# A change to a kernel

A Trainium2 kernel in raw Bass. Each change is traced through the code before it is run; then its result is given, and at the end why.

## The inputs

From the reference program:

~~~python
kernel_name = 'mk_decoder_preln_d1_seqx_r4_597c94'
~~~

The reference program's inputs, by name, type and shape:

~~~text
x: float32 [16, 256, 256]
ctx_1024: float32 [16, 256, 256]
mask_BxS2_bf0: bool [16, 256]
L0_attn_W_qk: float32 [256, 256]
L0_attn_W_v: float32 [256, 256]
L0_attn_alibi_slope: float32 [1]
L0_xattn_wq: float32 [256, 256]
L0_xattn_wk: float32 [256, 256]
L0_xattn_wv: float32 [256, 256]
L0_xattn_wfc: float32 [256, 256]
L0_ffn_w_gate: float32 [256, 8]
L0_ffn_w_gate_up: float32 [8, 256, 2048]
L0_ffn_w_down: float32 [8, 1024, 256]
~~~

## The kernel

This version passes the check below. Parts that the changes do not touch are left out, as marked.

~~~python
from contextlib import ExitStack
import numpy as np
import concourse.bass as bass
from concourse import mybir
F32 = mybir.dt.float32
F16 = mybir.dt.float16
U32 = mybir.dt.uint32
I32 = mybir.dt.int32
U8 = mybir.dt.uint8
ALU = mybir.AluOpType
ACT = mybir.ActivationFunctionType
AX = mybir.AxisListType
B, S, D = 16, 256, 256
P = 128
NT = S // P
NC = D // P
H, HD = 16, 16
HJ = H // 2
E, F, TOPK = 8, 1024, 2
EPS_LN, EPS_GATE = 1e-5, 1e-9
SCALE = float(D) ** -0.5
# ... lines 22 to 41 left out
ROW, GATE = range(2)
FC = F // P
# ... lines 44 to 49 stand in the diff
GU_CHUNKS = 2 * F * NC // CHUNK
def decoder_layer(nc, x, ctx_t_in, mask, mask_t_in, w_qk, w_v, slope, wq, wk, wv, wfc, w_gate, w_gu, w_down, out):
    with ExitStack() as stack:
        def sb(name, shape, dt=F32):
            return stack.enter_context(nc.sbuf_tensor(name, shape, dt))
        attention = ExitStack()
        def ab(name, shape, dt=F32):
            return attention.enter_context(nc.sbuf_tensor(name, shape, dt))
# ... lines 58 to 64 left out
        normed = nc.dram_tensor("normed", [B * S + SLOT, D], F32, kind="Internal").ap()
        gu_split = nc.dram_tensor("gu_split", [E, P, 2, NC * 2 * F], F16, kind="Internal").ap()
        down_split = nc.dram_tensor("down_split", [E, P, 2, FC * D], F16, kind="Internal").ap()
        mask_rows = nc.dram_tensor("mask_rows", [B, S], F16, kind="Internal").ap()
        ident = sb("ident", [P, P])
        tri = sb("tri", [P, P], F16)
        ones = sb("ones", [P, P], F16)
        half_neg = sb("half_neg", [P, NT])
        iota_e = sb("iota_e", [P, E])
        ids = sb("ids", [P, B, NT, TOPK])
        slope_sb = sb("slope_sb", [P, 1])
        mask_u8 = sb("mask_u8", [B, S], U8)
        mask_t8 = sb("mask_t8", [P, NT, B], U8)
        mask_h = sb("mask_h", [B, S], F16)
        mask_bias = sb("mask_bias", [P, NT, B])
        wg_sb = sb("wg_sb", [P, NC, E])
        WQK, WK, WV1, WQ, WV2, WFC = range(6)
        HI, LO = 0, 1
        x_res = sb("x_res", [P, B * NT, D])
        stats = sb("stats", [P, NT, 6])
        stats2 = sb("stats2", [P, NT, 6])
        moments = sb("moments", [P, 2, NT, 2])
# ... lines 87 to 91 left out
        nmax = sb("nmax", [P, NT, 2, HJ])
        nmax_t = sb("nmax_t", [H, S], F16)
        rden = sb("rden", [P, NT, HJ // 2, 4])
# ... lines 95 to 111 left out
        chosen = sb("chosen", [P, NT, E], F16)
# ... lines 113 to 140 left out
        slot_entry = sb("slot_entry", [P, TABLE, 2])
        row_i = sb("row_i", [P, STREAMS], U32)
# ... lines 143 to 160 stand in the diff
        v1 = ab("v1", [P, NT, D])
        s1 = ab("s1", [P, P + S])
        p1 = ab("p1", [P, P + S])
# ... lines 164 to 170 stand in the diff
        k_lo = ab("k_lo", [P, NC, S], F16)
        w_split = ab("w_split", [P, 6, 2, NC, D], F16)
        Q_ROWS, MASK_ROW, MAX_ROW = 2 * HD, 6 * HD, 6 * HD + 1
# ... lines 174 to 180 stand in the diff
        o_nt = ab("o_nt", [P, NC, S])
        xn3 = ab("xn3", [P, 2, NT, D])
        xn3_t = ab("xn3_t", [P, NC, S])
        attention.close()
        wgu_sb, wd_sb = [], []
        for j in range(STREAMS):
            wgu_sb.append(sb(f"wgu_sb{j}", [P, 2, NC * 2 * F], F16))
            wd_sb.append(sb(f"wd_sb{j}", [P, 2, FC * D], F16))
        rows = sb("rows", [P, STREAMS, D])
        GAP = 2720
        sb("under_wfc", [P, GAP], U8)
        rows_hi = sb("rows_hi", [P, 2, NC, SLOT], F16)
        rows_lo = sb("rows_lo", [P, 2, NC, SLOT], F16)
        silu_g = sb("silu_g", [P, 2, 2 * SLOT])
        act_t = sb("act_t", [P, 2, 2 * SLOT])
        act_hi = sb("act_hi", [P, FP, 2 * SLOT], F16)
        act_lo = sb("act_lo", [P, FP, 2 * SLOT], F16)
        y_sb = sb("y_sb", [P, STREAMS, D])
        s_ring = [bank(f"s_ring{i}") for i in range(2)]
        t_ring = [bank(f"t_ring{i}") for i in range(2)]
        pv = bank("pv")
# ... lines 202 to 207 stand in the diff
            return t_ring[1] if isinstance(n, int) and n == 1 else front[1]
        def bank_v(n):
# ... lines 210 to 217 left out
        w_hi = sem("w_hi")
        w_lo = sem("w_lo")
        mask_set = sem("mask_set")
        rows_set = sem("rows_set")
# ... lines 222 to 224 left out
        xnt_ps, xnt_sb, xnt_lo, q1_ps, q1_sb, v1_ps, v1_sb = map(
            sem, "xnt_ps xnt_sb xnt_lo q1_ps q1_sb v1_ps v1_sb".split())
        sc_ps, s1_step, nmax1_sb, p1_sb, rsum1_sb = map(sem, "sc_ps s1_step nmax1_sb p1_sb rsum1_sb".split())
        p1t_ps, p1t_sb, at_ps, x1_sb = map(sem, "p1t_ps p1t_sb at_ps x1_sb".split())
        xn2t_ps, xn2t_sb, xn2t_lo, ctxt_sb, ctxt_lo = map(sem, "xn2t_ps xn2t_sb xn2t_lo ctxt_sb ctxt_lo".split())
        q_ps, qhi_sb, qlo_sb, k_ps, khi_sb, klo_sb = map(sem, "q_ps qhi_sb qlo_sb k_ps khi_sb klo_sb".split())
        v2_ps, v2_sb = sem("v2_ps"), sem("v2_sb")
# ... lines 232 to 235 left out
        st_ps, exp_sb, pv_ps, o_sb = map(sem, "st_ps exp_sb pv_ps o_sb".split())
        oq_ps, on_step, on_sb, ont_ps, ont_sb, ont_lo = map(sem, "oq_ps on_step on_sb ont_ps ont_sb ont_lo".split())
# ... lines 238 to 245 left out
        piece_hi, piece_split, piece_out = map(sem, "piece_hi piece_split piece_out".split())
# ... lines 247 to 270 left out
        def _(sp):
            def load_x(b, p):
                sp.dma_start(x_in[:, p], x[b].rearrange("(t p) d -> p t d", p=P)).then_inc(x_loaded[p], 16)
            def load_ctx(b, p):
                sp.dma_start(ctx_in[:, p], ctx_t_in[b].rearrange("(c p) q -> p c q", p=P)).then_inc(ctx_loaded[p], 16)
            def load_weight(i, w):
                sp.dma_start(w_raw[:, i], w.rearrange("(c p) n -> p c n", p=P)).then_inc(raw_loaded[i], 16)
# ... lines 278 to 288 left out
            sp.dma_start(mask_u8[:], mask).then_inc(consts_loaded, 16)
            sp.dma_start(mask_t8[:], mask_t_in.rearrange("(t p) b -> p t b", p=P)).then_inc(consts_loaded, 16)
            sp.dma_start(wg_sb[:], w_gate.rearrange("(c p) n -> p c n", p=P)).then_inc(gate_loaded, 16)
            load_weight(WFC, wfc)
# ... lines 293 to 296 left out
            def store_normed(c, p):
                sp.wait_ge(ln3_done, c + 1)
                sp.dma_start(normed[bass.ds(c * S, S)].rearrange("(t p) d -> p t d", p=P), xn3[:, p]
# ... lines 300 to 306 stand in the diff
                        src = w_gu[bass.ds(k, 1), q // 2 * P:(q // 2 + 1) * P, q % 2 * CHUNK:(q % 2 + 1) * CHUNK
                                   ].rearrange("e p n -> p (e n)")
                        sp.dma_start(w_piece[:, p, i], src).then_inc(piece_in[p], 16)
                    else:
                        r = (q - GU_CHUNKS) * 4
                        src = w_down[bass.ds(k, 1), r * P:(r + 4) * P].rearrange("e (c p) n -> p (e c) n", p=P)
                        sp.dma_start(w_piece[:, p, i].rearrange("p (c n) -> p c n", c=4), src).then_inc(piece_in[p], 16)
            def store_pieces(b, k, p):
                sp.wait_ge(piece_split, CHUNKS * b + CHUNKS)
                for i in range(CHUNKS):
                    q = p * CHUNKS + i
                    if q < GU_CHUNKS:
                        to = gu_split[bass.ds(k, 1), :, :, q * CHUNK:(q + 1) * CHUNK]
                    else:
                        to = down_split[bass.ds(k, 1), :, :, (q - GU_CHUNKS) * CHUNK:(q - GU_CHUNKS + 1) * CHUNK]
                    sp.dma_start(to.rearrange("e p a n -> p (e a) n"), w_halves[:, i]).then_inc(piece_out, 16)
            load_pieces(0, 0, 0)
            sp.wait_ge(q_zeroed, 1)
            for p in range(2):
                sp.wait_ge(k_zeroed, p + 1)
                sp.dma_start(q_stack[MASK_ROW:MASK_ROW + 1, p], row_const[0:HJ, 0]).then_inc(rows_set, 16)
                for r in range(2):
                    sp.dma_start(k_stack[MAX_ROW + r:MAX_ROW + r + 1, p, r], row_const[0:HJ, 1]).then_inc(rows_set, 16)
            sp.wait_ge(mask_rows_set, 1)
            sp.dma_start(mask_rows, mask_h[:]).then_inc(rows_set, 16)
# ... lines 332 to 351 left out
            def stack_k_hi(n, p):
                sp.wait_ge(khi_sb, n + 1)
                k_rows(k_hi, 0, p)
                k_rows(k_hi, Q_ROWS, p)
            def stack_k_lo(n, p):
                sp.wait_ge(klo_sb, n + 1)
                k_rows(k_lo, 2 * Q_ROWS, p)
# ... lines 359 to 365 left out
            def stack_max(s, p):
                sp.wait_ge(nmt_sb, s + 1)
# ... lines 368 to 374 stand in the diff
                sp.dma_start(wgu_sb[j][:], gu_split[bass.ds(e, 1)].rearrange("e p a n -> p (e a) n"), cond=cond
                             ).then_inc(wgu_in[j], 16)
# ... lines 377 to 429 left out
            sp.wait_ge(piece_out, 16 * CHUNKS * B)
            first = expert(0)
# ... lines 432 to 438 left out
            for j in range(1, STREAMS):
                if j == 2:
                    sp.wait_ge(x1_sb, B)
                    sp.wait_ge(xn2t_lo, B)
                    sp.wait_ge(ctxt_lo, B)
# ... lines 444 to 475 left out
        def _(pool):
# ... lines 477 to 540 left out
            def scatter(c, p, u):
                scatter_first(c, p, u)
                for i in range(1, NT * TOPK):
# ... lines 544 to 579 stand in the diff
                    rsqrt_norm1(b + 3)
# ... lines 581 to 587 stand in the diff
                if n:
                    f_norm1(b + 3, 1 - p)
# ... lines 590 to 593 left out
                pool.wait_ge(fill_step, 3)
                nc.gpsimd.dma_start(entries.rearrange("(p j) w -> p j w", p=P), fill[:]).then_inc(scattered[1], FILL)
# ... lines 596 to 617 stand in the diff
            first_fronts()
            iteration(0, 0, 0, False, True, True, True, True, False)
# ... lines 620 to 716 left out
        def _(act):
            def copy(to, frm):
                return nc.scalar.activation(to, frm, ACT.Copy)
            def as_chunks(bank_):
                return bank_[:].rearrange("p (c n) -> p c n", c=NC)
            act.wait_ge(ones_set, 1)
            for p in range(2):
                nc.scalar.activation(k_stack[:, p].rearrange("p r j q -> p (r j q)").bitcast(F32),
                                     ones[:, 0:1].to_broadcast([P, HJ * S]), ACT.Copy, scale=0.0).then_inc(k_zeroed, 1)
            def weight_hi(i):
                act.wait_ge(raw_loaded[i], 16)
                nc.scalar.activation(w_split[:, i, HI], w_raw[:, i], ACT.Copy, scale=PSCALE).then_inc(w_hi, 1)
            weight_hi(WQK)
            def f_xnt(n):
                act.wait_ge(xnt_ps, n + 1)
                nc.scalar.activation(xn_t[:], as_chunks(bank_a(n)), ACT.Copy, scale=XSCALE)
                nc.scalar.activation(xn_h[:, HI], as_chunks(bank_a(n)), ACT.Copy, scale=XSCALE).then_inc(xnt_sb, 1)
            def f_q1(n):
                act.wait_ge(q1_ps, n + 1)
                nc.scalar.activation(q1_t[:], as_chunks(bank_a(n)), ACT.Copy, scale=UNSCALE).then_inc(q1_sb, 1)
            def f_v1(n):
                act.wait_ge(v1_ps, n + 1)
                nc.scalar.activation(v1[:], as_chunks(bank_b(n)), ACT.Copy, scale=UNSCALE).then_inc(v1_sb, 1)
# ... lines 740 to 744 left out
            def f_probs_t(n):
                act.wait_ge(p1t_ps, n + 1)
                copy(p1_t[:], bank_a(n)[:, 0:3 * P].rearrange("p (b q) -> p b q", b=3)).then_inc(p1t_sb, 1)
            def f_xn2t(n):
                act.wait_ge(xn2t_ps, n + 1)
                nc.scalar.activation(xn2_t[:], as_chunks(bank_a(n)), ACT.Copy, scale=XSCALE)
                nc.scalar.activation(xn2_h[:, HI], as_chunks(bank_a(n)), ACT.Copy, scale=XSCALE).then_inc(xn2t_sb, 1)
            def f_ctxt(n, p, u):
# ... lines 753 to 760 stand in the diff
                    act.wait_ge(q_stacked[q], 16 * Q_STACKS * u)
                nc.scalar.activation(q_hi[:], as_chunks(bank_b(n)), ACT.Copy, scale=HSCALE * UNSCALE).then_inc(qhi_sb, 1)
            def f_k(n, q, u):
# ... lines 764 to 787 stand in the diff
                copy(o_t[:, p, jp], pv[:, 0:S]).then_inc(o_sb, 1)
            def t_ont(c):
                act.wait_ge(ont_ps, c + 1)
                nc.scalar.activation(o_nt[:], as_chunks(tail), ACT.Copy, scale=XSCALE)
                nc.scalar.activation(o_nh[:, HI], as_chunks(tail), ACT.Copy, scale=XSCALE).then_inc(ont_sb, 1)
            def t_xn3t(c):
                act.wait_ge(xn3t_ps, c + 1)
                copy(xn3_t[:], as_chunks(tail)).then_inc(xn3t_sb, 1)
            def t_gate(c):
                act.wait_ge(logits_sb, c + 1)
# ... lines 798 to 810 stand in the diff
                    f_xnt(b + 2)
                if t:
# ... lines 813 to 829 left out
                if f:
                    f_v1(b + 2)
                    f_probs_t(b + 2)
# ... lines 833 to 924 left out
            def rows_round(s, p):
                act.wait_ge(rt_ps, s + 1)
                nc.scalar.activation(rows_hi[:, p], rows_bank[:, 0:D].rearrange("p (c n) -> p c n", c=NC), ACT.Copy,
                                     scale=RSCALE).then_inc(rhi_sb, 1)
# ... lines 929 to 950 left out
            def slot(s, j, ahead):
                first = isinstance(s, int) and s == 0
                for f in range(FP):
# ... lines 954 to 956 left out
                    nc.scalar.activation(silu_g[:, f % 2], gu_ring[f][:, 0:2 * SLOT], ACT.Silu,
                                         scale=1 / (WSCALE * RSCALE)).then_inc(silu_sb, 1)
# ... lines 959 to 996 left out
        def _(vec):
# ... lines 998 to 1028 left out
            def f_scores(n):
# ... lines 1030 to 1032 left out
                nc.vector.scalar_tensor_tensor(s1[:], bank_a(n)[:, 0:P + S], SCALE / XSCALE, alibi[:], ALU.mult, ALU.add
# ... lines 1034 to 1042 left out
            def f_attn(n, p):
                vec.wait_ge(at_ps, n + 1)
                vec.wait_ge(rsum1_sb, n + 1)
                for t in range(NT):
                    o = nc.vector.scalar_tensor_tensor(
                        x_res[:, bass.ds(n * NT + t, 1)].rearrange("p a d -> p (a d)"),
                        bank_b(n)[:, t * D:(t + 1) * D], rsum1[:, t:t + 1], x_in[:, p, t], ALU.mult, ALU.add)
# ... lines 1050 to 1059 left out
            def f_q(n):
                vec.wait_ge(qhi_sb, n + 1)
                nc.vector.scalar_tensor_tensor(q_lo[:], bank_b(n)[:].rearrange("p (c n) -> p c n", c=NC),
# ... lines 1063 to 1069 stand in the diff
                    vec.wait_ge(s_ps, 16 * s + n + 1)
                    nc.vector.tensor_reduce(nmax[:, n // HJ, :, n % HJ],
                                            s_ring[n % 2][:].rearrange("p (r k) -> p r k", r=2),
                                            AX.X, ALU.max, negate=True).then_inc(smax, 1)
            def query_major(bank_):
                return bank_[:].rearrange("p (j c w) -> p j c w", j=HJ // 2, w=32)
            def t_recip(c, qt, bank_):
                vec.wait_ge(oq_ps, 2 * c + qt + 1)
                nc.vector.reciprocal(rden[:, qt], query_major(bank_)[:, :, :, HD]).then_inc(on_step, 1)
            def t_divide(c, qt, bank_):
                vec.wait_ge(on_step, 2 * c + qt + 1)
                for r in range(2):
                    m = nc.vector.tensor_tensor(
                        o_n[:, qt, r * P:(r + 1) * P].rearrange("p (j c d) -> p j c d", c=2, d=HD),
                        query_major(bank_)[:, :, 2 * r:2 * r + 2, 0:HD],
                        rden[:, qt, :, 2 * r:2 * r + 2].unsqueeze(3).to_broadcast([P, HJ // 2, 2, HD]), ALU.mult)
                m.then_inc(on_sb, 1)
            def t_norm(c, first, second):
                t_recip(c, 0, first)
                t_recip(c, 1, second)
                t_divide(c, 0, first)
                t_divide(c, 1, second)
            def t_add(c):
                vec.wait_ge(fc_ps, c + 1)
                nc.vector.scalar_tensor_tensor(residual(c), tail[:].rearrange("p (t d) -> p t d", t=NT), UNSCALE,
# ... lines 1095 to 1115 left out
            def t_shift(c):
                vec.wait_ge(gate_step, GATE_STEPS * c + 1)
                nc.vector.tensor_tensor(logits[:], gate_logits(), lmax[:].unsqueeze(2).to_broadcast([P, NT, E]),
                                        ALU.subtract).then_inc(logits_sb, 1)
# ... lines 1120 to 1316 left out
                nc.vector.memset(v_aug[:, :, :, :, HD:HD + 1], 1.0)
            def first_norm():
                normalise(x_in[:, 0], xn, 0, moments[:, 0], rstd[:, 0], ln1_rstd, ln1_done)
            def weight_rest(i):
                vec.wait_ge(w_hi, i + 1)
                nc.vector.scalar_tensor_tensor(w_split[:, i, LO], w_raw[:, i], PSCALE, w_split[:, i, HI],
                                               ALU.mult, ALU.subtract).then_inc(w_lo, 1)
            def query_zero():
                nc.vector.memset(q_stack[:], 0.0).then_inc(q_zeroed, 1)
            def masks():
                vec.wait_ge(consts_loaded, 16 * CONST_LOADS)
                nc.vector.tensor_scalar(mask_h[:], mask_u8[:], MASK_K, None, ALU.mult).then_inc(mask_rows_set, 1)
# ... lines 1329 to 1459 left out
            def rows_rest(s, p):
                vec.wait_ge(rhi_sb, s + 1)
                nc.vector.scalar_tensor_tensor(rows_lo[:, p], rows_bank[:, 0:D].rearrange("p (c n) -> p c n", c=NC),
                                               RSCALE, rows_hi[:, p], ALU.mult, ALU.subtract).then_inc(rlo_sb, 1)
            def act_rest(s, f):
                vec.wait_ge(ahi_sb, FP * s + f + 1)
                nc.vector.tensor_tensor(act_lo[:, f], act_t[:, f % 2], act_hi[:, f], ALU.subtract).then_inc(alo_sb, 1)
# ... lines 1467 to 1502 left out
            def slot(s, j, g, more, ahead):
                first = isinstance(s, int) and s == 0
# ... lines 1505 to 1560 left out
        def _(pe):
            def transpose(to, frm):
                return nc.tensor.transpose(to, frm, ident[0:frm.shape[0], 0:frm.shape[0]])
            def transpose_tiles(bank_, src):
                for t in range(NT):
                    for c in range(NC):
                        o = transpose(bank_[:, c * S + t * P:c * S + (t + 1) * P], src[:, t, c * P:(c + 1) * P])
                return o
            def project_t(bank_, w, src, ob, products, start=False, stop=False):
                for i, (a, r) in enumerate(products):
                    for c in range(NC):
                        o = nc.tensor.matmul(bank_[:, ob * S:(ob + 1) * S], w_split[:, w, a, c, ob * P:(ob + 1) * P],
                                             src[:, r, c], start=(start and i == 0 and c == 0),
                                             stop=(stop and i == len(products) - 1 and c == NC - 1))
                return o
            def project(bank_, src, w, t, products, start=False, stop=False):
                for i, (a, r) in enumerate(products):
                    for c in range(NC):
                        o = nc.tensor.matmul(bank_[:, t * D:(t + 1) * D], src[:, r, c, t * P:(t + 1) * P],
                                             w_split[:, w, a, c], start=(start and i == 0 and c == 0),
                                             stop=(stop and i == len(products) - 1 and c == NC - 1))
                return o
            OF_HI, OF_LO = ((HI, HI), (LO, HI)), ((HI, LO),)
            pe.wait_ge(pool_const, 15)
            def weights(n, w):
                if isinstance(n, int) and n == 0:
                    pe.wait_ge(w_lo, w + 1)
            def f_xnt(n):
                pe.wait_ge(ln1_done, n + 1)
                if not isinstance(n, int) or n > 1:
                    pe.wait_ge(v2_sb, n)
                transpose_tiles(bank_a(n), xn).then_inc(xnt_ps, 1)
            def f_q1(n):
                weights(n, WQK)
                pe.wait_ge(xnt_sb, n + 1)
                project_t(bank_a(n), WQK, xn_h, 0, OF_HI, start=True)
            def f_q1_rest(n):
                pe.wait_ge(xnt_lo, n + 1)
                project_t(bank_a(n), WQK, xn_h, 0, OF_LO, stop=True)
                project_t(bank_a(n), WQK, xn_h, 1, OF_HI + OF_LO, start=True, stop=True).then_inc(q1_ps, 1)
            def f_k(n):
                weights(n, WK)
                pe.wait_ge(ctxt_sb, n + 1)
                if isinstance(n, int) and n == 2:
                    pe.wait_ge(qlo_sb, 1)
                elif not isinstance(n, int) or n > 2:
                    pe.wait_ge(qlo_sb, n)
                project_t(bank_b(n), WK, ctx_h, 0, OF_HI, start=True)
            def f_k_rest(n):
                pe.wait_ge(ctxt_lo, n + 1)
                project_t(bank_b(n), WK, ctx_h, 0, OF_LO, stop=True)
                project_t(bank_b(n), WK, ctx_h, 1, OF_HI + OF_LO, start=True, stop=True).then_inc(k_ps, 1)
            def f_scores(n):
                pe.wait_ge(q1_sb, n + 1)
                for q0, k1, to in ((0, P, 0), (P, S, P)):
                    for c in range(NC):
# ... lines 1617 to 1619 left out
            def f_v1(n):
                weights(n, WV1)
                pe.wait_ge(klo_sb, n + 1)
                for t in range(NT):
                    o = project(bank_b(n), xn_h, WV1, t, OF_HI + OF_LO, start=True, stop=True)
                o.then_inc(v1_ps, 1)
            def f_probs_t(n):
                pe.wait_ge(p1_sb, n + 1)
                for blk in range(3):
                    o = transpose(bank_a(n)[:, blk * P:(blk + 1) * P], p1[:, blk * P:(blk + 1) * P])
                o.then_inc(p1t_ps, 1)
# ... lines 1631 to 1640 left out
            def f_q(n):
                weights(n, WQ)
                pe.wait_ge(xn2t_sb, n + 1)
                project_t(bank_b(n), WQ, xn2_h, 0, OF_HI, start=True)
            def f_q_rest(n):
                pe.wait_ge(xn2t_lo, n + 1)
                project_t(bank_b(n), WQ, xn2_h, 0, OF_LO, stop=True)
                project_t(bank_b(n), WQ, xn2_h, 1, OF_HI + OF_LO, start=True, stop=True).then_inc(q_ps, 1)
            def f_v2(n):
                weights(n, WV2)
                weights(n, WFC)
                if isinstance(n, int) and n == 1:
                    pe.wait_ge(v2_sb, 1)
                elif not isinstance(n, int) or n > 1:
                    pe.wait_ge(xn2t_sb, n + 1)
# ... lines 1656 to 1658 left out
            def h_scores(s, p, u, n0, n1):
                for n in range(n0, n1):
                    qt, j = n // HJ, n % HJ
                    later = not isinstance(s, int)
                    if n == 0:
                        pe.wait_ge(k_stacked[p], 16 * K_STACKS * (u + 1))
                        pe.wait_ge(q_stacked[p], 16 * Q_STACKS * (u + 1))
                    if n >= 2:
                        pe.wait_ge(smax, 16 * s + n - 1)
                    elif n == 0 and (later or 1 < s < B - 1):
                        pe.wait_ge(on_sb, 2 * s - 3)
                    elif n == 0 and s > 0:
                        pe.wait_ge(nmt_sb, s)
                    elif n == 1 and (later or s > 1):
                        pe.wait_ge(on_sb, 2 * s - 2)
                    for r in range(2):
                        o = nc.tensor.matmul(s_ring[n % 2][:, r * S:(r + 1) * S],
                                             q_stack[:, p, j, qt * P:(qt + 1) * P], k_stack[:, p, r, j],
                                             start=True, stop=True)
                    o.then_inc(s_ps, 1)
# ... lines 1679 to 1683 left out
            def h_scores_t(b, p, g, r):
                jp, kt = g // 2, g % 2
                if g >= 1:
                    pe.wait_ge(exp_sb, 16 * b + 2 * g + r - 1)
                elif r == 1 and isinstance(b, int) and b == 0:
                    pe.wait_ge(qlo_sb, 2)
                for jj in range(2):
                    o = nc.tensor.matmul(t_ring[r][:, jj * S:(jj + 1) * S],
                                         k_stack[:, p, r, 2 * jp + jj, kt * P:(kt + 1) * P],
                                         q_stack[:, p, 2 * jp + jj], start=True, stop=True)
                o.then_inc(st_ps, 1)
            def h_values(b, p, g):
                jp, kt = g // 2, g % 2
                pe.wait_ge(exp_sb, 16 * b + 2 * g + 2)
                if g == 0:
                    pe.wait_ge(v2_sb, b + 1)
                if kt == 0 and (not isinstance(b, int) or b > 0 or jp >= 1):
                    pe.wait_ge(o_sb, 4 * b + jp)
                for r in range(2):
                    for jj in range(2):
# ... lines 1704 to 1710 stand in the diff
                if not isinstance(c, int) or c < B - 3:
                    if qt == 0:
                        pe.wait_ge(nmt_sb, c + 2)
                elif c == B - 2:
                    pe.wait_ge(v2_sb, B)
                elif c > 0:
                    pe.wait_ge(rank_sb, c)
                for jp in range(HJ // 2):
                    o = transpose(bank_[:, jp * P:(jp + 1) * P], o_t[:, p, jp, qt * P:(qt + 1) * P])
# ... lines 1720 to 1728 left out
            def t_fc(c):
                pe.wait_ge(ont_sb, c + 1)
                project(tail, o_nh, WFC, 0, OF_HI, start=True)
            def t_fc_rest(c):
                pe.wait_ge(ont_lo, c + 1)
                project(tail, o_nh, WFC, 0, OF_LO, stop=True)
                project(tail, o_nh, WFC, 1, OF_HI + OF_LO, start=True, stop=True).then_inc(fc_ps, 1)
            def t_xn3t(c, p):
                pe.wait_ge(ln3_done, c + 1)
                transpose_tiles(tail, xn3[:, p]).then_inc(xn3t_ps, 1)
            def t_gate(c):
                pe.wait_ge(xn3t_sb, c + 1)
                for t in range(NT):
                    for k in range(NC):
                        o = nc.tensor.matmul(tail[:, t * E:(t + 1) * E], xn3_t[:, k, t * P:(t + 1) * P], wg_sb[:, k],
                                             start=(k == 0), stop=(k == NC - 1))
                o.then_inc(gate_ps, 1)
# ... lines 1746 to 1753 left out
            def iteration(b, p, h, c, t, s, f, n):
# ... lines 1755 to 1763 left out
                if t:
                    pe.wait_ge(max_stacked[p], 16 * h + 16)
                    h_scores_t(b, p, 0, 0)
                    h_scores_t(b, p, 0, 1)
# ... lines 1768 to 1773 left out
                if t:
                    h_scores_t(b, p, 1, 0)
                if f:
                    f_q1_rest(b + 2)
                if t:
                    h_scores_t(b, p, 1, 1)
                if c:
                    t_fc(b - 1)
                if s:
                    h_scores(b + 1, q, h + p, 0, 2)
# ... lines 1784 to 1787 left out
                if s:
                    h_scores(b + 1, q, h + p, 2, 3)
                if t:
# ... lines 1791 to 1809 stand in the diff
                if t:
                    h_scores_t(b, p, 3, 0)
                    h_scores_t(b, p, 3, 1)
                if s:
                    h_scores(b + 1, q, h + p, 7, 8)
                if f:
                    f_attn(b + 2)
                if s:
                    h_scores(b + 1, q, h + p, 8, 9)
# ... lines 1819 to 1828 stand in the diff
                if t:
                    h_scores_t(b, p, 5, 0)
                if s:
# ... lines 1832 to 1845 stand in the diff
                    h_scores(b + 1, q, h + p, 12, 14)
                if t:
# ... lines 1848 to 1858 stand in the diff
                if f:
                    f_v2(b + 2)
# ... lines 1861 to 1867 left out
            def before_last():
# ... lines 1869 to 1872 left out
                h_scores_t(b, p, 0, 0)
                h_scores_t(b, p, 0, 1)
                t_ont(b - 1)
                h_scores_t(b, p, 1, 0)
# ... lines 1877 to 1917 stand in the diff
            def first_fronts():
                f_xnt(0)
# ... lines 1920 to 1924 left out
                f_v1(0)
                f_probs_t(0)
# ... lines 1927 to 1934 left out
                f_probs_t(1)
# ... lines 1936 to 1938 left out
                f_v1(1)
                f_attn(1)
                f_v2(1)
                h_scores(0, 0, 0, 0, 14)
                f_xn2t(1)
                h_scores(0, 0, 0, 14, 16)
# ... lines 1945 to 1993 left out
            def last_tail(s, f):
# ... lines 1995 to 2003 left out
                if s == 3 and f == 1:
                    t_xn3t(B - 1, 1)
                if s == 3 and f == 3:
                    t_gate(B - 1)
                if s == 5 and f == 0:
                    t_rank(B - 1)
            def slot(s, j, g, ahead):
# ... lines 2011 to 2013 left out
                for f in range(FP):
# ... lines 2015 to 2022 left out
                    elif not isinstance(s, int) or s > 0:
                        down(s - 1, (j - 1) % STREAMS, g - (0 if j else 1), FP - 2 + f)
            before_last()
            def last_attention():
# ... lines 2027 to 2030 left out
                pe.wait_ge(max_stacked[1], 16 * (B // 2))
# ... lines 2032 to 2038 stand in the diff
                    if g == 2:
# ... lines 2040 to 2047 left out
                    if g == 5:
                        t_xn3t(b - 1, 0)
                    if g == 6:
# ... lines 2051 to 2056 stand in the diff
                slot(s, s % STREAMS, s // STREAMS, True)
            with pe.Fori(2, GROUPS - 1) as g:
# ... lines 2059 to 2064 left out
def kernel(x, ctx_1024, mask_BxS2_bf0, L0_attn_W_qk, L0_attn_W_v, L0_attn_alibi_slope, L0_xattn_wq, L0_xattn_wk,
# ... lines 2066 to 2068 left out
    def by_head(w):
        return w.T.reshape(D, 2, HJ // 2, 2, HD).transpose(0, 3, 1, 4, 2).reshape(D, D)
# ... lines 2071 to 2078 left out
    out = nc.dram_tensor("out", (B * S + SLOT, D), F32, kind="ExternalOutput").ap()
    decoder_layer(nc, **aps, out=out)
    r = run_bass_kernel_spmd(nc, [{f"in_{k}": v for k, v in given.items()}], core_ids=[0])
    return r.results[0]["out"][:B * S].reshape(B, S, D)
~~~

## The check

Each version is built for the chip and then run in the instruction-level simulator with its race detector on. The run must end, and the outputs must be finite and agree with the reference within bounds. A version can fail by a data race, a semaphore race, a deadlock, NaN or inf, wrong values, a read of memory that it has not written, or a refusal by the build. The simulator fills memory that was never written with NaN and refuses most reads of bytes that still belong to an earlier tile.

## Change 1, to the kernel above

~~~diff
--- before.py
+++ after.py
@@ -44,6 +44,7 @@
 WSCALE, RSCALE, ASCALE = 128.0, 32.0, 32.0
 PSCALE, XSCALE = 128.0, 32.0
 UNSCALE = 1 / (PSCALE * XSCALE)
+UNSCALE_W = 1 / PSCALE
 CHUNK = 1024
 CHUNKS = 3
 LOCKED = 256
@@ -143,18 +144,16 @@
         place_i = sb("place_i", [P, STREAMS], U32)
         slot_gate = sb("slot_gate", [P, STREAMS])
         w_piece = ab("w_piece", [P, 2, CHUNKS, CHUNK])
-        w_scaled = ab("w_scaled", [P, CHUNKS, CHUNK])
         w_halves = ab("w_halves", [P, CHUNKS, 2, CHUNK], F16)
-        w_raw = w_scaled[:].rearrange("p i c -> p (i c)")[:, 0:6 * NC * D].rearrange("p (i c n) -> p i c n", i=6, c=NC)
+        x_in = ab("x_in", [P, 2, NT, D])
+        ctx_in = ab("ctx_in", [P, 2, NC, S])
+        xn_h = ab("xn_h", [P, 2, NC, S], F16)
+        ctx_h = ab("ctx_h", [P, 2, NC, S], F16)
         fill_i = ab("fill_i", [P, ENTRIES // P], I32)
         fill = ab("fill", [P, ENTRIES // P, 2])
         alibi = ab("alibi", [P, P + S])
         row_const = ab("row_const", [H, 3, S], F16)
-        xn_h = ab("xn_h", [P, 2, NC, S], F16)
-        ctx_h = ab("ctx_h", [P, 2, NC, S], F16)
         xn2_h = ab("xn2_h", [P, 2, NC, S], F16)
-        x_in = ab("x_in", [P, 2, NT, D])
-        ctx_in = ab("ctx_in", [P, 2, NC, S])
         xn = ab("xn", [P, NT, D])
         xn_t = ab("xn_t", [P, NC, S])
         q1_t = ab("q1_t", [P, NC, S])
@@ -164,7 +163,6 @@
         p1_t = ab("p1_t", [P, 3, P])
         xn2 = ab("xn2", [P, NT, D])
         xn2_t = ab("xn2_t", [P, NC, S])
-        ctx_t = ab("ctx_t", [P, NC, S])
         q_hi = ab("q_hi", [P, NC, S], F16)
         q_lo = ab("q_lo", [P, NC, S], F16)
         k_hi = ab("k_hi", [P, NC, S], F16)
@@ -174,7 +172,8 @@
         k_stack = ab("k_stack", [P, 2, 2, HJ, S], F16)
         q_stack = ab("q_stack", [P, 2, HJ, S], F16)
         v_aug = ab("v_aug", [P, 2, NT, H, 32])
-        probs_t = ab("probs_t", [P, 2, 2, 2, S])
+        probs_t = ab("probs_t", [P, 3, 2, 2, S])
+        w_raw = probs_t[:].rearrange("p g r j q -> p (g r j q)").rearrange("p (i c n) -> p i c n", i=6, c=NC)
         o_nh = ab("o_nh", [P, 2, NC, S], F16)
         o_t = ab("o_t", [P, 2, HJ // 2, S])
         o_n = ab("o_n", [P, NT, D])
@@ -202,6 +201,8 @@
         front = [bank(f"front{i}") for i in range(2)]
         tail = bank("tail")
         gu_ring = front + t_ring
+        def probs_of(g):
+            return 0 if g % 2 else 1 + g // 2 % 2
         def bank_a(n):
             return t_ring[0] if isinstance(n, int) and n == 1 else front[0]
         def bank_b(n):
@@ -300,7 +301,7 @@
                              ).then_inc(normed_out[p], 16)
             def load_pieces(b, k, p):
                 if not isinstance(b, int) or b >= 2:
-                    sp.wait_ge(piece_hi, CHUNKS * (b - 1))
+                    sp.wait_ge(piece_split, CHUNKS * (b - 1))
                 for i in range(CHUNKS):
                     q = p * CHUNKS + i
                     if q < GU_CHUNKS:
@@ -368,7 +369,7 @@
                 sp.dma_start(q_stack[MAX_ROW:MAX_ROW + 2, p], nmax_t[:]).then_inc(max_stacked[p], 16)
             def load_next(n, p):
                 sp.wait_ge(x1_sb, n - 1)
-                sp.wait_ge(ctxt_sb, n - 1)
+                sp.wait_ge(ctxt_lo, n - 1)
                 load_x(n, p)
                 load_ctx(n, p)
             def load_gate_up(e, j, cond=None):
@@ -544,36 +545,36 @@
                     scatter_part(p, i)
             def rest(src, halves, ready, lo, n):
                 pool.wait_ge(ready, n + 1)
-                nc.gpsimd.tensor_tensor(halves[:, LO], src[:], halves[:, HI], ALU.subtract).then_inc(lo, 1)
+                nc.gpsimd.tensor_tensor(halves[:, LO], src, halves[:, HI], ALU.subtract).then_inc(lo, 1)
             def xn_rest(n):
-                rest(xn_t, xn_h, xnt_sb, xnt_lo, n)
-            def ctx_rest(n):
-                rest(ctx_t, ctx_h, ctxt_sb, ctxt_lo, n)
+                rest(xn_t[:], xn_h, xnt_sb, xnt_lo, n)
+            def ctx_rest(n, p):
+                rest(ctx_in[:, p], ctx_h, ctxt_sb, ctxt_lo, n)
             def xn2_rest(n):
-                rest(xn2_t, xn2_h, xn2t_sb, xn2t_lo, n)
+                rest(xn2_t[:], xn2_h, xn2t_sb, xn2t_lo, n)
             def out_rest(c):
-                rest(o_nt, o_nh, ont_sb, ont_lo, c)
-            def split_lo(k, i):
+                rest(o_nt[:], o_nh, ont_sb, ont_lo, c)
+            def split_lo(k, i, p):
                 pool.wait_ge(piece_hi, CHUNKS * k + i + 1)
                 pool.sem_inc(pool_passed, 1)
                 for c in range(0, CHUNK, LOCKED):
-                    o = nc.gpsimd.tensor_tensor(w_halves[:, i, 1, c:c + LOCKED], w_scaled[:, i, c:c + LOCKED],
+                    o = nc.gpsimd.tensor_tensor(w_halves[:, i, 1, c:c + LOCKED], w_piece[:, p, i, c:c + LOCKED],
                                                 w_halves[:, i, 0, c:c + LOCKED], ALU.subtract)
                 o.then_inc(piece_split, 1)
             def iteration(b, p, h, c, t, s, f, n, parted):
                 if f:
-                    ctx_rest(b + 2)
+                    ctx_rest(b + 2, p)
                     xn_rest(b + 2)
                 if parted:
                     scatter_first(b - 2, p, h + p - 1)
                 if c:
                     out_rest(b - 1)
                 if f:
-                    split_lo(b + 2, 0)
+                    split_lo(b + 2, 0, p)
                 if parted:
                     scatter_part(p, 1)
                 if f:
-                    split_lo(b + 2, 1)
+                    split_lo(b + 2, 1, p)
                 if c:
                     rsqrt_tail(b - 1)
                 if n:
@@ -581,7 +582,7 @@
                 if parted:
                     scatter_part(p, 2)
                 if f:
-                    split_lo(b + 2, 2)
+                    split_lo(b + 2, 2, p)
                     rsqrt_norm2(b + 2)
                 if parted:
                     scatter_part(p, 3)
@@ -596,22 +597,22 @@
             def first_fronts():
                 rsqrt_norm1(0)
                 xn_rest(0)
-                ctx_rest(0)
+                ctx_rest(0, 0)
                 rsqrt_norm1(1)
                 alibi_select()
                 f_norm1(1, 1)
-                split_lo(0, 0)
+                split_lo(0, 0, 0)
                 xn_rest(1)
-                split_lo(0, 1)
+                split_lo(0, 1, 0)
                 rsqrt_norm2(0)
-                split_lo(0, 2)
-                ctx_rest(1)
+                split_lo(0, 2, 0)
+                ctx_rest(1, 1)
                 xn2_rest(0)
                 rsqrt_norm1(2)
                 f_norm1(2, 0)
-                split_lo(1, 0)
-                split_lo(1, 1)
-                split_lo(1, 2)
+                split_lo(1, 0, 1)
+                split_lo(1, 1, 1)
+                split_lo(1, 2, 1)
                 rsqrt_norm2(1)
                 fill_entries()
                 xn2_rest(1)
@@ -753,8 +754,7 @@
                 act.wait_ge(ctx_loaded[p], 16 * u + 16)
                 if not isinstance(n, int) or n > 0:
                     act.wait_ge(v2_ps, n)
-                nc.scalar.activation(ctx_t[:], ctx_in[:, p], ACT.Copy, scale=XSCALE)
-                nc.scalar.activation(ctx_h[:, HI], ctx_in[:, p], ACT.Copy, scale=XSCALE).then_inc(ctxt_sb, 1)
+                nc.scalar.activation(ctx_h[:, HI], ctx_in[:, p], ACT.Copy).then_inc(ctxt_sb, 1)
             def f_q(n, q, u):
                 act.wait_ge(q_ps, n + 1)
                 if not isinstance(n, int) or n > 0:
@@ -764,24 +764,28 @@
                 act.wait_ge(k_ps, n + 1)
                 if not isinstance(n, int) or n > 0:
                     act.wait_ge(k_stacked[q], 16 * K_STACKS * u)
-                nc.scalar.activation(k_hi[:], as_chunks(bank_b(n)), ACT.Copy, scale=UNSCALE).then_inc(khi_sb, 1)
+                nc.scalar.activation(k_hi[:], as_chunks(bank_b(n)), ACT.Copy, scale=UNSCALE_W).then_inc(khi_sb, 1)
             def f_v2(n, p):
                 act.wait_ge(v2_ps, n + 1)
                 if not isinstance(n, int) or n >= 2:
                     act.wait_ge(pv_ps, 8 * n - 8)
                 nc.scalar.activation(v_aug[:, p, :, :, 0:HD], bank_v(n)[:].rearrange("p (t h d) -> p t h d", t=NT, h=H),
-                                     ACT.Copy, scale=UNSCALE).then_inc(v2_sb, 1)
+                                     ACT.Copy, scale=UNSCALE_W).then_inc(v2_sb, 1)
             def h_max(s):
                 act.wait_ge(nmt_ps, s + 1)
                 nc.scalar.activation(nmax_t[:], s_ring[0][0:H, 0:S], ACT.Copy, scale=MAX_Q).then_inc(nmt_sb, 1)
             def h_exp(b, g, r):
                 act.wait_ge(st_ps, 16 * b + 2 * g + r + 1)
-                if r == 0 and (not isinstance(b, int) or b > 0 or g >= 2):
-                    act.wait_ge(pv_ps, 8 * b + g - 1)
-                elif r == 0 and g == 0:
+                first = isinstance(b, int) and b == 0
+                if r == 0 and first and g == 0:
                     act.wait_ge(mask_set, 1)
+                    act.wait_ge(w_lo, 6)
+                elif r == 0 and g % 2 == 0 and not (first and g == 2):
+                    act.wait_ge(pv_ps, HJ * b + g - 3)
+                elif r == 0 and g % 2 == 1 and not (first and g == 1):
+                    act.wait_ge(pv_ps, HJ * b + g - 1)
                 act.sem_inc(act_passed, 1)
-                nc.scalar.activation(probs_t[:, g % 2, r], t_ring[r][:].rearrange("p (j q) -> p j q", j=2),
+                nc.scalar.activation(probs_t[:, probs_of(g), r], t_ring[r][:].rearrange("p (j q) -> p j q", j=2),
                                      ACT.Exp, bias=mask_bias[:, g % 2, bass.ds(b, 1)]).then_inc(exp_sb, 1)
             def h_out(b, p, jp):
                 act.wait_ge(pv_ps, 8 * b + 2 * jp + 2)
@@ -798,13 +802,11 @@
                 nc.scalar.activation(gexp[:], logits[:], ACT.Exp).then_inc(gexp_sb, 1)
             def split_hi(k, i, p, u):
                 act.wait_ge(piece_in[p], 16 * CHUNKS * u)
-                if isinstance(k, int) and k == 0:
-                    act.wait_ge(w_lo, 2 * i + 2)
-                elif i == 0:
+                if i == 0 and not (isinstance(k, int) and k == 0):
                     act.wait_ge(piece_split, CHUNKS * k)
                     act.wait_ge(piece_out, 16 * CHUNKS * k)
                 nc.scalar.activation(w_halves[:, i, 0], w_piece[:, p, i], ACT.Copy, scale=WSCALE)
-                nc.scalar.activation(w_scaled[:, i], w_piece[:, p, i], ACT.Copy, scale=WSCALE).then_inc(piece_hi, 1)
+                nc.scalar.activation(w_piece[:, p, i], w_piece[:, p, i], ACT.Copy, scale=WSCALE).then_inc(piece_hi, 1)
             def iteration(b, p, h, c, t, s, f, n):
                 if f:
                     f_ctxt(b + 2, p, h + 1)
@@ -1063,7 +1065,7 @@
                                                HSCALE * UNSCALE, q_hi[:], ALU.mult, ALU.subtract).then_inc(qlo_sb, 1)
             def f_k(n):
                 vec.wait_ge(khi_sb, n + 1)
-                nc.vector.scalar_tensor_tensor(k_lo[:], bank_b(n)[:].rearrange("p (c n) -> p c n", c=NC), UNSCALE,
+                nc.vector.scalar_tensor_tensor(k_lo[:], bank_b(n)[:].rearrange("p (c n) -> p c n", c=NC), UNSCALE_W,
                                                k_hi[:], ALU.mult, ALU.subtract).then_inc(klo_sb, 1)
             def h_max(s, n0, n1):
                 for n in range(n0, n1):
@@ -1704,7 +1706,7 @@
                         q = 32 * (2 * r + jj)
                         o = nc.tensor.matmul(pv[q:q + 32, 0:S],
                                              v_aug[:, p, kt, HJ * r + 2 * jp + jj],
-                                             probs_t[:, g % 2, r, jj], start=(kt == 0), stop=(kt == 1))
+                                             probs_t[:, probs_of(g), r, jj], start=(kt == 0), stop=(kt == 1))
                 o.then_inc(pv_ps, 1)
             def t_half(c, p, qt, bank_):
                 pe.wait_ge(o_sb, 4 * c + 4)
@@ -1791,19 +1793,18 @@
                     h_scores_t(b, p, 2, 0)
                 if s:
                     h_scores(b + 1, q, h + p, 3, 4)
+                if f:
+                    f_v1(b + 2)
+                if s:
+                    h_scores(b + 1, q, h + p, 4, 5)
+                if t:
+                    h_scores_t(b, p, 2, 1)
+                if f:
+                    f_probs_t(b + 2)
+                if s:
+                    h_scores(b + 1, q, h + p, 5, 6)
                 if t:
                     h_values(b, p, 0)
-                if f:
-                    f_v1(b + 2)
-                if s:
-                    h_scores(b + 1, q, h + p, 4, 5)
-                if t:
-                    h_scores_t(b, p, 2, 1)
-                if f:
-                    f_probs_t(b + 2)
-                if s:
-                    h_scores(b + 1, q, h + p, 5, 6)
-                if t:
                     h_values(b, p, 1)
                 if s:
                     h_scores(b + 1, q, h + p, 6, 7)
@@ -1819,10 +1820,10 @@
                 if t:
                     h_scores_t(b, p, 4, 0)
                     h_scores_t(b, p, 4, 1)
+                if c:
+                    t_xn3t(b - 1, q)
+                if t:
                     h_values(b, p, 2)
-                if c:
-                    t_xn3t(b - 1, q)
-                if t:
                     h_values(b, p, 3)
                 if s:
                     h_scores(b + 1, q, h + p, 9, 10)
@@ -1832,14 +1833,14 @@
                     h_scores(b + 1, q, h + p, 10, 11)
                 if t:
                     h_scores_t(b, p, 5, 1)
+                    h_scores_t(b, p, 6, 0)
+                if s:
+                    h_scores(b + 1, q, h + p, 11, 12)
+                if c:
+                    t_gate(b - 1)
+                if t:
+                    h_scores_t(b, p, 6, 1)
                     h_values(b, p, 4)
-                    h_scores_t(b, p, 6, 0)
-                if s:
-                    h_scores(b + 1, q, h + p, 11, 12)
-                if c:
-                    t_gate(b - 1)
-                if t:
-                    h_scores_t(b, p, 6, 1)
                     h_values(b, p, 5)
                     h_scores_t(b, p, 7, 0)
                 if s:
@@ -1848,11 +1849,10 @@
                     h_scores_t(b, p, 7, 1)
                 if f:
                     f_xn2t(b + 2)
+                if s:
+                    h_scores(b + 1, q, h + p, 14, 15)
                 if t:
                     h_values(b, p, 6)
-                if s:
-                    h_scores(b + 1, q, h + p, 14, 15)
-                if t:
                     h_values(b, p, 7)
                 if s:
                     h_scores(b + 1, q, h + p, 15, 16)
@@ -1877,41 +1877,41 @@
                 t_fc(b - 1)
                 h_scores_t(b, p, 1, 1)
                 h_scores(b + 1, q, h + p, 0, 2)
-                h_values(b, p, 0)
                 t_fc_rest(b - 1)
                 h_scores_t(b, p, 2, 0)
                 h_scores(b + 1, q, h + p, 2, 3)
                 h_scores_t(b, p, 2, 1)
+                h_values(b, p, 0)
                 h_values(b, p, 1)
                 h_scores(b + 1, q, h + p, 3, 4)
                 h_scores_t(b, p, 3, 0)
                 h_scores(b + 1, q, h + p, 4, 5)
                 h_scores_t(b, p, 3, 1)
-                h_values(b, p, 2)
                 h_scores(b + 1, q, h + p, 5, 6)
                 h_scores_t(b, p, 4, 0)
                 h_scores(b + 1, q, h + p, 6, 7)
                 h_scores_t(b, p, 4, 1)
+                h_values(b, p, 2)
                 h_values(b, p, 3)
                 h_scores(b + 1, q, h + p, 7, 8)
                 t_xn3t(b - 1, q)
                 h_scores_t(b, p, 5, 0)
                 h_scores(b + 1, q, h + p, 8, 9)
                 h_scores_t(b, p, 5, 1)
-                h_values(b, p, 4)
                 h_scores(b + 1, q, h + p, 9, 10)
                 h_scores_t(b, p, 6, 0)
                 h_scores(b + 1, q, h + p, 10, 11)
                 h_scores_t(b, p, 6, 1)
+                h_values(b, p, 4)
                 h_values(b, p, 5)
                 h_scores(b + 1, q, h + p, 11, 12)
                 t_gate(b - 1)
                 h_scores_t(b, p, 7, 0)
                 h_scores(b + 1, q, h + p, 12, 13)
                 h_scores_t(b, p, 7, 1)
-                h_values(b, p, 6)
                 h_scores(b + 1, q, h + p, 13, 14)
                 h_scores(b + 1, q, h + p, 14, 15)
+                h_values(b, p, 6)
                 h_values(b, p, 7)
                 h_scores(b + 1, q, h + p, 15, 16)
                 h_max(b + 1)
@@ -2032,7 +2032,8 @@
                 for g in range(HJ):
                     h_scores_t(b, 1, g, 0)
                     h_scores_t(b, 1, g, 1)
-                    if g > 0:
+                    if g in (2, 4, 6):
+                        h_values(b, 1, g - 2)
                         h_values(b, 1, g - 1)
                     if g == 1:
                         t_ont(b - 1)
@@ -2051,6 +2052,7 @@
                         gate_up(0, 0, 1)
                     if g == 7:
                         t_gate(b - 1)
+                h_values(b, 1, HJ - 2)
                 h_values(b, 1, HJ - 1)
             last_attention()
             for s in range(2 * STREAMS):
~~~

### Trace

1. Hunks in order.
- Constants: UNSCALE_W = 1/PSCALE.
- SBUF: w_scaled removed; x_in, ctx_in, xn_h, ctx_h moved directly after w_halves; ctx_t removed; probs_t grows from 2 to 3 groups; w_raw becomes a view of probs_t.
- probs_of(g) added.
- SP: load_pieces waits on piece_split; load_next waits on ctxt_lo.
- Pool: ctx_rest reads ctx_in[:, p]; split_lo reads w_piece[:, p, i].
- ACT: f_ctxt is one copy with no scale; f_k and f_v2 use UNSCALE_W; h_exp gets new pv_ps waits and w_lo 6; split_hi scales w_piece in place.
- DVE: k_lo uses UNSCALE_W.
- PE: h_values reads probs_of(g), and its calls move later, in pairs.
- Unchanged: GAP = 2720 and every SBUF allocation after attention.close().

2. Does the in-place w_piece lose a guard? For k=2, load_pieces waits piece_split >= 3, meaning batch 0's three pieces have been read by Pool. ACT writes only after `act.wait_ge(piece_in[p], 16 * CHUNKS * u)`, and Pool waits piece_hi >= 3k+i+1. The w_halves refill waits piece_split 3k and piece_out 48k. This holds for k=0, k=2 and k=15.

3. Context scale: ctx_h now holds ctx and w_split holds 128*w, so PSUM holds 128*k. UNSCALE_W = 1/128 matches in f_k on ACT, f_k on DVE, and f_v2. The low half has a coarser absolute step, about 2^-24, which is small. ctx_in for batch n overwrites n-2, and ctxt_lo >= n-1 covers Pool's read of it. ACT's read precedes ctxt_sb, on which Pool waited.

4. w_raw in probs_t: 3*2*2*256 = 3072 fp32 elements, and 6*2*256 = 3072. The first exp waits w_lo >= 6, after DVE's last read of w_raw. PE f_v2(0) itself needs w_lo 6 through weights(n, WFC), so no cycle appears there.

5. probs ring: g = 0..7 maps to 1,0,2,0,1,0,2,0. Odd g reuses slot 0 of g-2, and pv_ps >= 8b+g-1 means values g-2 are done. Even g reuses g-4, and pv_ps >= 8b+g-3 means values g-4 are done. At g=0 of batch b, 8b-3 covers g=4 of b-1, and g=2 asks 8b-1, covering g=6. For b=0, g=3 asks 2 and g=4 asks 1, both right.

6. Does the later h_values deadlock? In before_last, h_scores_t(2,1) needs exp(1,1), whose wait is skipped or satisfied by earlier batches. h_scores_t(3,1) needs exp(2,1), which needs pv_ps 8b-1. h_scores_t(4,0) needs exp(3,0), which needs pv_ps 8b+2; values 0 and 1 are already issued. h_scores_t(6,0) needs exp(5,0), which needs 8b+4; values 3 come before it. In last_attention, values 0 and 1 are issued after scores of g=2, whose own need is exp of g=1. No cycle is found in the printed order. h_out's calls lie in left-out lines.

7. Layout. After attention.close() the expert buffers start where w_piece started. Bytes per partition from that base, old: w_piece 24576 + w_scaled 12288 + w_halves 12288 = 49152. Then fill_i + fill (X bytes), alibi and row_const 3072, three halves 6144, x_in and ctx_in 8192, xn/xn_t/q1_t 6144, v1 2048, s1/p1/p1_t 4608, xn2/xn2_t/ctx_t 6144, q/k halves 4096. So w_split began at 89600+X, its WFC part at 99840+X to 101888+X, and k_stack at 101888+X.

8. The expert side: each stream takes 16384 + 8192 = 24576. STREAMS is not printed. With 4, the weights end at 98304, rows at 102400, and under_wfc spans 102400 to 105120. In the old layout WFC lies exactly under that gap if X is 2560 to 3232. ENTRIES is not printed, but one full 4096-entry table per expert gives 256 or more per partition, so X is about 3072 to 3232. The name and the number 2720 fit, which supports both assumed values.

9. New layout: w_piece + w_halves + x_in + ctx_in + xn_h + ctx_h = 49152 again. Then X + 3072 + 2048 + 6144 + 2048 + 4608 + 4096 + 4096 puts w_split at 75264+X. With X = 3168: w_split 78432, WFC 88672 to 90720, k_stack 90720 to 107104, q_stack to 115296. Everything from w_split to probs_t dropped by 14336 bytes, while GAP did not move.

10. Is stream 1 over x_in, ctx_in, xn_h and ctx_h a fault? SP loads j=1 before the printed x1_sb wait. The waits of stack_q for batch 15 may already cover it, but those lines are left out, so this stays open.

11. Is stream 3 safe? wgu_sb3 is 73728 to 90112 and now covers part of WFC, which t_fc(15) still reads in the last tail. wd_sb3, 90112 to 98304, covers k_stack[:, 0], idle in last attention. The printed waits ahead, x1_sb B, xn2t_lo B and ctxt_lo B, say nothing of fc_ps. Formerly none was needed there.

12. Are rows and rows_hi safe? k_stack[:, 1] is 98912 to 107104. rows begins at 98304 and its stream 0 part reaches 99328, so it covers k_stack[:, 1, 0, 0]. rows_hi begins at 105120, inside k_stack[:, 1, 1]. In last_attention PE runs `h_scores_t(b, 1, g, 1)` up to g=7, reading k_stack[:, 1, 1, 6:8] at 106080 to 107104. Yet `gate_up(0, 0, 1)` is issued before the g=7 tail work, so slot 0's rows_hi and rows_lo must be written by ACT and DVE while this attention is under way. The code is built for that overlap, and the writers wait on rt_ps and rhi_sb, not on st_ps of batch 15. In the old layout those bytes were k_stack[:, 0], idle for p=1. Now they belong to the half in use.

13. Forecast: semaphore arithmetic, scales and the probs ring hold. The unchanged gap leaves WFC and k_stack[:, 1] under expert buffers that are filled during the last attention. Nothing printed orders those writes with PE's reads. Wrong values could follow, but the race detector should meet the unordered accesses first. The remaining doubt is in the unprinted constants and SP lines.

Verdict before the run: it fails with a data race (chance of passing: 17 in 100).

### Result

The version failed with a data race.

~~~text
RaceCondition: Single-core race (core 0)
WRITE(rows) without proper synchronization with prior op READ(k_stack) which is PE instruction #3235, but this WRITE is only synchronized with PE instructions through #3230. The current op is SDMA packets on SWDGE queue 0 (qPoolDynamic) engines 0,1,2,3,4,5,6,7,8,9,10,11,12,13,14,15 (#53 on engine 0).
Prior Instruction I-8476 :  PE Matmult wait:S[exp_sb]>=238 out=[dt.float32@t_ring1_set:[[512, 128], [1, 256]]] in=[dt.float16@q_stack_set+1536:[[4096, 128], [1, 256]], dt.float16@k_stack_set+3712:[[8192, 128], [1, 128]]] start_tensor_calc=True stop_tensor_calc=True tile_size=(128, 128) tile_position=(0, 0) 
Current Instruction I-2194 :  PL DMACopy out=[dt.float32@rows_set:[[1024, 128], [1, 256]]] in=[dt.float32@normed_set:[[256, 3328], [1, 256]], dt.uint32@row_i_set:[[4, 128], [1, 1]], R[Pool_last_index_2192]] queue=qPoolDynamic mode=Copy oob_is_err=True cce_op=AluOpType.bypass single_packet=False ant_dge_precooked=False  update:S[rows_in0]+=16
~~~

## Trying a fix

Steps 9 and 12 found this layout fault. The message's `k_stack` read at element 3712 with `exp_sb` 238 is batch 14, g=7, r=1. With X = 3168 its bytes 98144 to 98400 cross `rows` at 98304. Restoring `w_split`'s former distance also cures step 11; step 10's stream 1 gets its wait earlier.

~~~diff
--- before.py
+++ after.py
@@ -168,4 +168,5 @@
         k_hi = ab("k_hi", [P, NC, S], F16)
         k_lo = ab("k_lo", [P, NC, S], F16)
+        ab("under_rows", [P, 14336], U8)
         w_split = ab("w_split", [P, 6, 2, NC, D], F16)
         Q_ROWS, MASK_ROW, MAX_ROW = 2 * HD, 6 * HD, 6 * HD + 1
@@ -439,5 +440,5 @@
             load_down(first, 0)
             for j in range(1, STREAMS):
-                if j == 2:
+                if j == 1:
                     sp.wait_ge(x1_sb, B)
                     sp.wait_ge(xn2t_lo, B)
~~~

With X = 3168 the pad puts `w_split` back at 92768, so `rows` lies over dead weights, WFC falls in the gap, and `rows_hi` starts in `k_stack[:, 0]`. Moving the wait adds no later dependency for SP. The main risk is space: the attention side grows by 14336, to 4096 bytes above the version before the change, and the persistent total is partly unprinted. It likely fits. A hidden race elsewhere is the smaller doubt. Chance of passing: 66 in 100.

The patched version was refused by the build.

~~~text
AssertionError: ran out of SBUF while allocating tensor xn3 (dt.float32[128, 2, 2, 256]); need 4096B, have 3296B (base=226048, top=229344)
  line 2083, in kernel: decoder_layer(nc, **aps, out=out)
  line 182, in decoder_layer: xn3 = ab("xn3", [P, 2, NT, D])
  line 58, in ab: return attention.enter_context(nc.sbuf_tensor(name, shape, dt))
~~~

### A second try, on top of the first

The first fault is untested: the build stopped first, and the patch fell short on space. Before `xn3` the base is 226048; `xn3` needs 4096 and `xn3_t` 2048 more, so the end is 232192, 2848 above the top 229344. The pad of 14336 outweighs what the change saved because `probs_t` grew by 4096. The distance to `w_split` must stay almost whole, so space must come elsewhere. `xn3_t` can share `o_nt`, saving 2048: PE waits `ont_lo` before finishing `t_fc`, long before `xn3t_ps`, and `t_gate(c)` precedes `t_ont(c + 1)` on PE. `mask_u8` and `mask_h`, 768 bytes, are read only at the start in the printed lines and fit inside the pad. Trimming the distance by 128 brings the saving to 2944.

~~~diff
--- before.py
+++ after.py
@@ -75,7 +75,5 @@
         ids = sb("ids", [P, B, NT, TOPK])
         slope_sb = sb("slope_sb", [P, 1])
-        mask_u8 = sb("mask_u8", [B, S], U8)
         mask_t8 = sb("mask_t8", [P, NT, B], U8)
-        mask_h = sb("mask_h", [B, S], F16)
         mask_bias = sb("mask_bias", [P, NT, B])
         wg_sb = sb("wg_sb", [P, NC, E])
@@ -168,5 +166,7 @@
         k_hi = ab("k_hi", [P, NC, S], F16)
         k_lo = ab("k_lo", [P, NC, S], F16)
-        ab("under_rows", [P, 14336], U8)
+        mask_u8 = ab("mask_u8", [B, S], U8)
+        mask_h = ab("mask_h", [B, S], F16)
+        ab("under_rows", [P, 13440], U8)
         w_split = ab("w_split", [P, 6, 2, NC, D], F16)
         Q_ROWS, MASK_ROW, MAX_ROW = 2 * HD, 6 * HD, 6 * HD + 1
@@ -181,5 +181,5 @@
         o_nt = ab("o_nt", [P, NC, S])
         xn3 = ab("xn3", [P, 2, NT, D])
-        xn3_t = ab("xn3_t", [P, NC, S])
+        xn3_t = o_nt
         attention.close()
         wgu_sb, wd_sb = [], []
~~~

The attention side should end 96 bytes below the top. WFC likely starts at 102880, above `rows`, and ends below `rows_hi`, so the gap still holds it. The shared `o_nt` is ordered by the tail's own chain. `act_hi` reaches about 192 bytes into `k_stack[:, 1]`, likely only with its last part, written after the last attention. Unprinted lines on mask reads and the stream waits are the remaining risk. Chance of passing: 76 in 100.

The patched version passed the check.

The run confirms that this placement builds and clears the reported race; it was not run on a chip. The patch cures by distance and gives up the SBUF space that change 1 had freed: the attention side ends 1152 bytes above its end before the change. The earlier stream 1 wait was never run alone and may be more order than needed. The positions and the `act_hi` reach rest on unprinted ENTRIES, SLOT and FP. The second try named only `act_hi`: `act_lo` and `y_sb` are allocated directly after it, so if it reaches `k_stack[:, 1]` they begin inside that half or beyond it, and the order of their writes stands in left-out lines.

## Why change 1 failed

An old buffer's reads and the writes of a buffer laid over them need either order from each read to each write, or different bytes. That rule comes from the message and the code. Before the change nothing ordered the gather behind these reads either: `rows` then lay over `w_split`, so placement alone protected them. A chip could be harmed too: nothing orders the DMA with the matmul, which could read gathered floats as keys. The Trainium skill's big-picture page calls unsynchronised concurrent access to one memory a real hazard. Corruption itself was not run.

The trace in hindsight. The trace's forecast was right, by the right mechanism but with the wrong half and time. Steps 9 and 12 decided it.

Step 12's "so it covers k_stack[:, 1, 0, 0]" is false as the whole coverage. At its own X, 98304 to 98912 is the end of `k_stack[:, 0]`, and 99328 stops short of the end of `k_stack[:, 1, 0, 0]`, at 99424. Step 11 missed the same strip: at that X `wd_sb3` covers `k_stack[:, 0]` except for its last 608 bytes, and `rows` falls on those. It also weighed that half only for the last attention, while `before_last` still reads it.

Step 13 blames "k_stack[:, 1]" and buffers "filled during the last attention". The reported read is of the other half, for batch 14. The first try credited steps 9 and 12 without correcting this.

Steps 8 and 9 guessed STREAMS and X. The message's `rows` step of 1024 elements settles 4 streams, and its overlap needs X above 3072, which 3168 meets.

Steps 10 to 12 leaned on left-out lines. Step 10's overlap remains in the patched version, now behind the earlier wait. Step 11's is gone: WFC and `k_stack` lie beyond `wd_sb3`. Step 12's `rows_hi` again starts in `k_stack[:, 0]`. The runs did not show whether steps 10 and 11, or step 12's `rows_hi`, were faults of their own.

The first try called space its main risk, and the build refused it for that.

To carry over. When a change shrinks one side of a hand-aligned SBUF overlay, recompute both sides' offsets, then check every read and write of the old buffers, in each ring half, against every write of the buffer that now covers those bytes: either the old access is ordered before the new write, or the bytes must differ. Here the reads in question were those of the last two batches. Before padding the distance back, add up what the change allocated behind it.
